# A change to a kernel

A Trainium2 kernel in raw Bass. Each change is traced through the code before it is run; then its result is given, and at the end why.

## The inputs

From the reference program:

~~~python
kernel_name = 'mk_conv_preact_d4_conv_nchw2048_r2_3e54d6'
~~~

The reference program's inputs, by name, type and shape:

~~~text
x: float32 [4, 1024, 32, 32]
L0_conv_cfc_w: float32 [1024, 3]
L0_conv_bn_w: float32 [1024]
L0_conv_bn_b: float32 [1024]
L1_conv_cfc_w: float32 [1024, 3]
L1_conv_bn_w: float32 [1024]
L1_conv_bn_b: float32 [1024]
L2_conv_cfc_w: float32 [1024, 3]
L2_conv_bn_w: float32 [1024]
L2_conv_bn_b: float32 [1024]
L3_conv_conv_w: float32 [1024, 1024, 1, 9]
L3_conv_conv_b: float32 [1024]
L3_conv_prelu_a: float32 []
~~~

## The kernel

This version passes the check below. Parts that the changes do not touch are left out, as marked.

~~~python
import concourse.bass as bass
from concourse import mybir
from contextlib import ExitStack
import itertools
def gated_norm_and_column_scan_kernel(nc, x_cols, w_t, gate_params, conv_bias, prelu_slope, out_cols):
    fp32 = mybir.dt.float32
    fp32r = mybir.dt.float32r
    bf16 = mybir.dt.bfloat16
    i32 = mybir.dt.int32
    ALU = mybir.AluOpType
    ACT = mybir.ActivationFunctionType
    AX = mybir.AxisListType
    P, CT, COLS, NH = x_cols.shape
    N = 4
    H = NH // N
    C = CT * P
    PIX = H * COLS
    LAYERS = gate_params.shape[1]
    GROUP = C // 32
    NSTAT = 3
    MEDIAN_RANK = C * NSTAT // 2 - 1
    GN_EPS = 1e-5
    BN_DIV = 1.0 / (1.0 + 1e-5) ** 0.5
    HALF = C // 2
    STEPS = 2 * (COLS - 1)
    SEARCH_LO, SEARCH_WIDTH = -149 / 256, 2.0
    MARKS = P // N
    CELLS = [32, 32, 32, 32, 16]
    ROUNDS = len(CELLS)
    STEP = [SEARCH_WIDTH / 32 ** (k + 1) for k in range(ROUNDS - 1)]
    STEP.append(STEP[-1] / CELLS[-1])
    VALUES = NSTAT * CT
    SPREAD = VALUES * P
    ACT_SHARE = SPREAD // 2
    BIG = 1e30
    COPY_COL = COLS - 4
    WARM_UPS = 11
    ctx = ExitStack()
    with ctx:
        def sb(name, shape, dt=fp32):
            return ctx.enter_context(nc.sbuf_tensor(name, shape, dt))
        def pb(name, shape, dt=fp32):
            return ctx.enter_context(nc.psum_tensor(name, shape, dt))
        def sem(name):
            return ctx.enter_context(nc.semaphore(name))
        x_sb = sb("x_sb", [P, CT, COLS, NH])
        w_hi = sb("w_hi", [P, CT, C], fp32r)
        landing = ExitStack()
        w_raw = landing.enter_context(nc.sbuf_tensor("w_raw", [P, CT, C], fp32))
# ... lines 50 to 52 left out
        ident = sb("ident", [P, P])
        a_scale = sb("a_scale", [P, N, CT])
        a_shift = sb("a_shift", [P, N, CT])
# ... lines 56 to 62 left out
        def tmp(name, shape, dt=fp32):
            return scratch.enter_context(nc.sbuf_tensor(name, shape, dt))
        bn_parts = tmp("bn_parts", [P, CT, N, 2, 6])
        half_max = tmp("half_max", [P, 2, N, CT])
        mean_div = tmp("mean_div", [P, N, CT])
        mean_var = tmp("mean_var", [P, N, CT, 2])
        stat = tmp("stat", [P, N, NSTAT, CT])
        unit = tmp("unit", [P, N, NSTAT, CT])
        tall = tmp("tall", [P, N, NSTAT, CT])
        cube = tmp("cube", [P, N, NSTAT + 1, CT])
        below_flags = tmp("below_flags", [P, SPREAD - ACT_SHARE], mybir.dt.uint8)
        params = tmp("params", [P, LAYERS, NSTAT + 2, CT])
        group_ones = tmp("group_ones", [P, P])
        ones_bf = tmp("ones_bf", [P, P], bf16)
        ones = tmp("ones", [P, P])
# ... lines 78 to 80 left out
        thr = tmp("thr", [P, ROUNDS])
        advance = tmp("advance", [P, ROUNDS])
        base = tmp("base", [P, ROUNDS + 1])
        last_step = tmp("last_step", [P, N])
        lo_by_image = tmp("lo_by_image", [P, N])
        below = tmp("below", [P, ROUNDS])
        balance = tmp("balance", [P, ROUNDS])
        excess = tmp("excess", [P, 1])
        under = tmp("under", [P, 1], bf16)
        under_steps = tmp("under_steps", [P, 2, N], bf16)
        spread = tmp("spread", [P, 2, N, VALUES])
        tops = tmp("tops", [P, 2 * N])
        middle = tmp("middle", [2 * N, 1])
        fold = tmp("fold", [2 * N, N])
        halves = tmp("halves", [2 * N, N])
        rstd = tmp("rstd", [P, 2, N, CT])
        var = tmp("var", [P, 2, N, CT])
        t1 = tmp("t1", [P, 2, N, CT])
        t2 = tmp("t2", [P, 2, N, CT])
        gate = tmp("gate", [P, N, CT])
        grow = tmp("grow", [P, N, CT])
        pull = tmp("pull", [P, N, CT])
        scaled = tmp("scaled", [P, N, CT])
        scratch.close()
        s_hi = sb("s_hi", [P, CT, NH], fp32r)
        s_lo = sb("s_lo", [P, CT, NH], fp32r)
        act_buf = sb("act_buf", [P, HALF])
        spreading = ExitStack()
        ps_values = spreading.enter_context(nc.psum_tensor("ps_values", [P, SPREAD], fp32))
# ... lines 110 to 113 left out
        ps_turn = [ps_turns[:, r * 512:(r + 1) * 512] for r in range(2)]
        ps_below = pb("ps_below", [P, 2 * 512])
        ps_group = pb("ps_group", [P, 512])
        ps_means = ps_group[:, 0:N * CT]
        ps_cell = ps_group[:, 64:65]
        ps_floors = ps_group[:, 128:128 + 2 * N]
        ps_second = pb("ps_second", [P, 512])
        ps_var = ps_second[:, 0:N * CT]
        ps_mid = ps_second[:, 64:64 + P]
        ps_med = ps_second[:, 256:256 + N]
        ps_warm = ps_below[:, 0:512]
# ... lines 125 to 135 left out
        means_asked = sem("means_asked")
        means_given = sem("means_given")
        vars_asked = sem("vars_asked")
        vars_given = sem("vars_given")
        consts_ready = sem("consts_ready")
        unit_ready = sem("unit_ready")
        dve_copied = sem("dve_copied")
        act_copied = sem("act_copied")
        pool_copied = sem("pool_copied")
        x_back = sem("x_back")
        spread_low = sem("spread_low")
# ... lines 147 to 150 left out
        act_counted = sem("act_counted")
        below_ready = sem("below_ready")
# ... lines 153 to 157 left out
        median_ready = sem("median_ready")
# ... lines 159 to 181 left out
        block = ctx.enter_context(nc.Block())
        W_LOADS = 2 * CT
        MASKS = 4
        CONSTS = 4 + ROUNDS - 1
        def w_half(tile, h):
            return tile[:, h // 2, (h % 2) * HALF:(h % 2 + 1) * HALF]
        def over_rows(v, cts=CT):
            return v[:, :, :].rearrange("p n c -> p c n").unsqueeze(3).broadcast_to([P, cts, N, H])
        def column(w, ct0=0, cts=CT):
            return x_sb[:, ct0:ct0 + cts, bass.ds(w, 1), :].rearrange("p c w m -> p c (w m)")
        def by_image(col):
            return col.rearrange("p c (n h) -> p c n h", n=N)
        waste = [t[:, :].rearrange("p (w h) -> p w h", w=COLS) for t in (ps_prods, ps_turns)]
        def vector_images(ct):
            return 2 - ct % 2
        act_passes = 1 + sum(2 * (N - vector_images(ct)) for ct in range(CT))
        def copies(k, c0):
            col = x_sb[:, c0:c0 + 4, COPY_COL + k, :].rearrange("p c (n j) -> p c n j", n=N)
            each = unit[:, :, k, c0:c0 + 4].rearrange("p n c -> p c n").unsqueeze(3).broadcast_to([P, 4, N, MARKS])
            return col, each
        act_signs = stage[:, 0:ACT_SHARE // 2].bitcast(bf16)
        stage_col = stage[:, :].rearrange("p (c m) -> p c m", c=CT)
        spare_col = column(COLS - 1)
        @block.sync
        def _(sp):
            for ct in range(CT):
                for b in range(2):
                    cols = slice(b * COLS // 2, (b + 1) * COLS // 2)
                    sp.dma_start(x_sb[:, ct, cols, :], x_cols[:, ct, cols, :]).then_inc(x_loaded[ct][b], 16)
            for ct in range(CT):
                sp.dma_start(w_raw[:, ct, :], w_t[:, ct, :]).then_inc(w_loaded[ct], 16)
# ... lines 213 to 235 left out
        def _(pool):
# ... lines 237 to 253 left out
            pool.tensor_scalar(blocks_bf[:, :], group_ones[:, :], float(GROUP), 0.0, ALU.mult, ALU.add)\
                .then_inc(consts_ready, 1)
            image_of = group_ones[:, :].rearrange("p (n j) -> p n j", n=N)[:, :, 0]
            pool.tensor_scalar(last_step[:, :], image_of, GROUP * STEP[-1], 0.0, ALU.mult, ALU.add)\
                .then_inc(consts_ready, 1)
            pool.iota(places[:, :], [[-MARKS, N]], base=1, channel_multiplier=1,
                      allow_small_or_imprecise_dtypes=True).then_inc(masks_started, 1)
            pool.wait_ge(masks_started, 4)
            pool.tensor_tensor(places[:, :], places[:, :], image_of, ALU.mult).then_inc(masks_started, 1)
            pool.wait_ge(masks_started, 5)
            pool.tensor_tensor(places[:, 0:2], places[:, 0:2], places[:, 2:4], ALU.add).then_inc(masks_started, 1)
# ... lines 265 to 288 left out
            w_halves = iter(range(W_LOADS))
            def split_low():
                for h in itertools.islice(w_halves, 1):
                    pool.wait_ge(w_hi_done, h // 2 + 1)
                    pool.tensor_tensor(w_half(w_lo, h), w_half(w_raw, h), w_half(w_hi, h).bitcast(fp32), ALU.subtract)\
                        .then_inc(w_lo_done, 1)
            for layer in range(LAYERS):
                pool.wait_ge(unit_ready, 2 * layer + 2)
                pool.tensor_copy(*copies(2, 4)).then_inc(pool_copied, 1)
                pool.wait_ge(spread_high, layer + 1)
                if layer > 0:
                    split_low()
                split_low()
                for k in range(1, ROUNDS):
                    pool.wait_ge(thr_ready, layer * (ROUNDS - 1) + k)
                    pool.tensor_tensor(base[:, k + 1:k + 2], thr[:, k:k + 1], advance[:, k:k + 1], ALU.add)\
                        .then_inc(base_ready, 1)
                    if k == ROUNDS - 1:
                        pool.wait_ge(base_ready, (layer + 1) * (ROUNDS - 1))
                        firsts = ident[:, :].rearrange("p (n j) -> p n j", n=N)[:, :, 0]
                        pool.tensor_scalar(lo_by_image[:, :], firsts, base[:, ROUNDS:ROUNDS + 1], 0.0, ALU.mult, ALU.add)\
# ... lines 310 to 319 left out
        def _(act):
# ... lines 321 to 326 left out
            def plane_sum(n, ct, func, out, **affine):
                nonlocal passes
                if passes >= 2:
                    act.wait_ge(act_summed, passes - 1)
                act.activation(waste[passes % 2], x_sb[:, ct, :, n * H:(n + 1) * H], func,
                               accum_out=out, **affine).then_inc(act_summed, 1)
                passes += 1
# ... lines 334 to 347 left out
            def split_high(count):
                for ct in itertools.islice(w_tiles, count):
                    act.wait_ge(w_loaded[ct], 16)
                    act.activation(w_hi[:, ct, :], w_raw[:, ct, :], ACT.Copy).then_inc(w_hi_done, 1)
            def count_signs(layer, k):
                act.activation(act_signs, ps_values[:, 0:ACT_SHARE], ACT.Sign, bias=thr[:, k:k + 1], scale=-1.0,
                               accum_out=balance[:, k:k + 1]).then_inc(act_counted, 1)
            split_high(3)
            act.wait_ge(consts_ready, CONSTS)
            for layer in range(LAYERS):
                act.wait_ge(unit_ready, 2 * layer + 1)
                for c0 in (0, 4):
                    act.activation(*copies(0, c0), ACT.Copy).then_inc(act_copied, 1)
                act.wait_ge(unit_ready, 2 * layer + 2)
                act.activation(*copies(2, 0), ACT.Copy).then_inc(act_copied, 1)
                act.wait_ge(spread_low, layer + 1)
                if layer > 0:
                    act.wait_ge(act_counted, layer * ROUNDS)
                count_signs(layer, 0)
                for k in range(1, ROUNDS):
                    act.wait_ge(thr_ready, layer * (ROUNDS - 1) + k)
                    act.wait_ge(act_counted, layer * ROUNDS + k)
                    count_signs(layer, k)
                act.wait_ge(logits_ready, layer + 1)
# ... lines 372 to 397 left out
        def _(pe):
            pe.wait_ge(masks_ready, MASKS)
            pe.wait_ge(consts_ready, CONSTS)
            def keep_warm(count, bank):
                for _ in range(count):
                    pe.matmul(bank[:, :], ones_bf[:, :], ones_bf[:, :].unsqueeze(1).broadcast_to([P, 4, P]), start=True, stop=True)
            pe.wait_ge(act_summed, act_passes - 4)
            keep_warm(10, ps_warm)
            for layer in range(LAYERS + 1):
                pe.wait_ge(means_asked, layer + 1)
                pe.matmul(ps_means, group_ones[:, :], stat[:, :, 0, :], start=True, stop=True)\
                    .then_inc(means_given, 1)
                keep_warm(1, ps_warm)
                pe.wait_ge(vars_asked, layer + 1)
                pe.matmul(ps_var, group_ones[:, :], t1[:, 0, :, :].rearrange("p n c -> p (n c)"),
                          start=True, stop=True).then_inc(vars_given, 1)
                if layer == LAYERS:
                    break
                keep_warm(8, ps_warm)
                for s in range(VALUES):
                    k, c = divmod(s, CT)
                    if s == 0:
                        pe.wait_ge(act_copied, 3 * layer + 1)
                    if s == 4:
                        pe.wait_ge(act_copied, 3 * layer + 2)
                    if s == 8:
                        pe.wait_ge(dve_copied, 2 * layer + 1)
                    if s == 12:
                        pe.wait_ge(dve_copied, 2 * layer + 2)
                    if s == 16:
                        pe.wait_ge(act_copied, 3 * layer + 3)
                    if s == 20:
                        pe.wait_ge(pool_copied, layer + 1)
                    last = pe.transpose(ps_values[:, s * P:(s + 1) * P], x_sb[:, c, COPY_COL + k, :], ident[:, :])
                    if s == ACT_SHARE // P - 1:
                        last.then_inc(spread_low, 1)
                last.then_inc(spread_high, 1)
                keep_warm(3, ps_second)
                for k in range(ROUNDS - 1):
                    pe.wait_ge(under_ready, layer * (ROUNDS - 1) + k + 1)
                    pe.matmul(ps_cell, blocks_bf[:, :], under[:, :], start=True, stop=True).then_inc(cells_counted, 1)
                    if k < ROUNDS - 2:
                        keep_warm(4, ps_second)
                pe.wait_ge(lo_ready, layer + 1)
                pe.matmul(ps_floors, ones[:, :], lo_by_image[:, :].unsqueeze(1).broadcast_to([P, 2, N]),
                          start=True, stop=False)
                pe.wait_ge(below_ready, layer + 1)
                pe.matmul(ps_floors, ones_bf[:, :], under_steps[:, :, :].rearrange("p u n -> p (u n)"),
                          start=False, stop=True).then_inc(floors_ready, 1)
                pe.wait_ge(tops_ready, layer + 1)
                pe.matmul(ps_mid[0:2 * N, 0:P], tops[:, :], ident[:, :], start=True, stop=True)\
                    .then_inc(tops_turned, 1)
                pe.wait_ge(median_ready, layer + 1)
                pe.matmul(ps_med, ones[0:2 * N, :], halves[:, :], start=True, stop=True)\
                    .then_inc(median_spread, 1)
                keep_warm(4, ps_warm)
            pe.wait_ge(w_lo_done, W_LOADS)
            for _ in range(WARM_UPS):
                pe.matmul(ps_warm, w_hi[:, 0, 0:P], w_hi[:, 0, 0:HALF], start=True, stop=True)
            def unit_products(c, k, between=None):
                w_cols = slice(c * HALF, (c + 1) * HALF)
                pe.matmul(ps_prod[c], s_hi[:, k, :], w_hi[:, k, w_cols], start=(k == 0), stop=False)
                if between:
                    between()
                pe.matmul(ps_prod[c], s_hi[:, k, :], w_lo[:, k, w_cols], start=False, stop=False)
                return pe.matmul(ps_prod[c], s_lo[:, k, :], w_hi[:, k, w_cols],
                                 start=False, stop=(k == CT - 1))
            def turn(r, copies):
                pe.wait_ge(raw_copied, copies)
                for j in range(2):
                    q = 2 * r + j
                    last = pe.transpose(ps_turn[r][:, j * P:(j + 1) * P], act_buf[:, q * P:(q + 1) * P], ident[:, :])
                last.then_inc(transposed, 1)
# ... lines 471 to 500 left out
        def _(dve):
            links = [0]
            def link(ins):
                links[0] += 1
                ins.then_inc(dve_link, 1)
                dve.wait_ge(dve_link, links[0])
            def rsqrt(out, a, u, v):
                link(dve.tensor_scalar(out.bitcast(i32), a.bitcast(i32), -0.5, float(0x5F3759DF), ALU.mult, ALU.add))
                for _ in range(3):
                    link(dve.tensor_tensor(u, out, out, ALU.mult))
                    link(dve.scalar_tensor_tensor(v, u, -0.5, a, ALU.mult, ALU.mult))
                    link(dve.scalar_tensor_tensor(out, v, 1.5, out, ALU.add, ALU.mult))
            group_var, plane_var = var[:, 0, :, :], var[:, 1, :, :]
            group_rstd, plane_rstd = rstd[:, 0, :, :], rstd[:, 1, :, :]
            for ct in range(CT):
# ... lines 516 to 525 left out
                                             x_sb[:, ct, cols, :].rearrange("p w (n h) -> p n w h", n=N),
                                             AX.XY, ALU.max)
            link(last)
            dve.tensor_tensor(stat[:, :, 1, :], half_max[:, 0, :, :], half_max[:, 1, :, :], ALU.max)
            dve.wait_ge(act_summed, act_passes)
            dve.tensor_copy(stat[:, :, 0, :], mean_var[:, :, :, 0]).then_inc(means_asked, 1)
            dve.tensor_scalar(plane_var, mean_var[:, :, :, 1], PIX / (PIX - 1.0), 1e-30, ALU.mult, ALU.max)
            dve.memset(a_scale[:, :, :], 1.0)
            link(dve.memset(a_shift[:, :, :], 0.0))
            dve.wait_ge(masks_ready, MASKS)
            dve.wait_ge(consts_ready, CONSTS)
            dve.wait_ge(params_loaded, 48)
            dve.wait_ge(folded, 2 * LAYERS + 2)
            dve.tensor_tensor(fold[:, :], ident[0:2 * N, 0:N], ident[0:2 * N, N:2 * N], ALU.add)
            def group_norm(layer):
                if layer > 0:
                    dve.tensor_tensor(plane_var, stat[:, :, 2, :], stat[:, :, 2, :], ALU.mult)
                dve.wait_ge(means_given, layer + 1)
                means = ps_means.rearrange("p (n c) -> p n c", n=N)
                link(dve.tensor_tensor(unit[:, :, 0:2, :], stat[:, :, 0:2, :],
                                       means.unsqueeze(2).broadcast_to([P, N, 2, CT]), ALU.subtract))
                link(dve.tensor_tensor(t2[:, 0, :, :], unit[:, :, 0, :], unit[:, :, 0, :], ALU.mult))
                dve.scalar_tensor_tensor(t1[:, 0, :, :], plane_var, (PIX - 1.0) / PIX, t2[:, 0, :, :],
                                         ALU.mult, ALU.add).then_inc(vars_asked, 1)
                if layer > 0:
                    link(dve.tensor_tensor(pull[:, :, :], pull[:, :, :], grow[:, :, :], ALU.mult))
                    dve.tensor_tensor(a_scale[:, :, :], a_scale[:, :, :], scaled[:, :, :], ALU.add)
                    link(dve.tensor_tensor(a_shift[:, :, :], a_shift[:, :, :], pull[:, :, :], ALU.add))
                link(dve.tensor_tensor(pull[:, :, :], a_shift[:, :, :], means, ALU.subtract))
                dve.wait_ge(vars_given, layer + 1)
                link(dve.tensor_scalar(group_var.rearrange("p n c -> p (n c)"), ps_var,
                                       GN_EPS, None, ALU.add))
                if layer > 0:
                    rsqrt(group_rstd, group_var, t1[:, 0, :, :], t2[:, 0, :, :])
                else:
                    both = "p a n c -> p (a n c)"
                    rsqrt(*(t[:, :, :, :].rearrange(both) for t in (rstd, var, t1, t2)))
                    link(dve.tensor_tensor(stat[:, :, 2, :], plane_var, plane_rstd, ALU.mult))
            def median(layer):
                values = unit[:, :, :, :].rearrange("p n k c -> p n (k c)")
                dve.wait_ge(spread_high, layer + 1)
                for k in range(ROUNDS):
                    if k > 0:
                        dve.wait_ge(thr_ready, layer * (ROUNDS - 1) + k)
                    link(dve.tensor_scalar(below_flags[:, :], ps_values[:, ACT_SHARE:SPREAD], thr[:, k:k + 1],
                                           ACT_SHARE / 2 - MEDIAN_RANK - 0.25, ALU.is_lt, ALU.add,
                                           accum_out=below[:, k:k + 1]))
                    dve.wait_ge(act_counted, layer * ROUNDS + k + 1)
                    if k < ROUNDS - 1:
                        dve.scalar_tensor_tensor(under[:, :], below[:, k:k + 1], -2.0, balance[:, k:k + 1],
                                                 ALU.mult, ALU.is_ge).then_inc(under_ready, 1)
                        if k > 0:
                            dve.wait_ge(base_ready, layer * (ROUNDS - 1) + k)
                        dve.wait_ge(cells_counted, layer * (ROUNDS - 1) + k + 1)
                        dve.scalar_tensor_tensor(thr[:, k + 1:k + 2], ps_cell, STEP[k], base[:, k + 1:k + 2],
                                                 ALU.mult, ALU.add).then_inc(thr_ready, 1)
                last = ROUNDS - 1
                link(dve.scalar_tensor_tensor(excess[:, :], balance[:, last:last + 1], 0.5, below[:, last:last + 1],
                                              ALU.mult, ALU.add))
                for upper in range(2):
                    ins = dve.scalar_tensor_tensor(under_steps[:, upper, :], excess[:, :].broadcast_to([P, N]),
                                                   float(upper), last_step[:, :], ALU.is_le, ALU.mult)
                ins.then_inc(below_ready, 1)
                dve.wait_ge(floors_ready, layer + 1)
                floors = ps_floors.rearrange("p (u n) -> p u n", u=2)
                each = values.unsqueeze(1).broadcast_to([P, 2, N, VALUES])
                link(dve.tensor_tensor(spread[:, :, :, :], each,
                                       floors.unsqueeze(3).broadcast_to([P, 2, N, VALUES]), ALU.is_lt))
                link(dve.scalar_tensor_tensor(spread[:, :, :, :], spread[:, :, :, :], -BIG, each,
                                              ALU.mult, ALU.subtract))
                dve.tensor_reduce(tops[:, :].rearrange("p (u n) -> p u n", u=2), spread[:, :, :, :], AX.X, ALU.max)\
                    .then_inc(tops_ready, 1)
                dve.wait_ge(tops_turned, layer + 1)
                link(dve.tensor_reduce(middle[:, :], ps_mid[0:2 * N, 0:P], AX.X, ALU.max))
                dve.tensor_scalar(halves[:, :], fold[:, :], middle[:, 0:1], -0.5, ALU.mult, ALU.mult)\
                    .then_inc(median_ready, 1)
                dve.wait_ge(median_spread, layer + 1)
            for layer in range(LAYERS):
                dve.tensor_copy(cube[:, :, NSTAT, :],
                                params[:, layer, NSTAT + 1, :].unsqueeze(1).broadcast_to([P, N, CT]))
                group_norm(layer)
                dve.tensor_tensor(unit[:, :, 0:2, :], unit[:, :, 0:2, :],
                                  group_rstd.unsqueeze(2).broadcast_to([P, N, 2, CT]), ALU.mult).then_inc(unit_ready, 1)
                dve.tensor_tensor(unit[:, :, 2, :], stat[:, :, 2, :], group_rstd, ALU.mult).then_inc(unit_ready, 1)
                dve.wait_ge(unit_ready, 2 * layer + 1)
                for c0 in (0, 4):
                    dve.tensor_copy(*copies(1, c0)).then_inc(dve_copied, 1)
                median(layer)
                link(dve.tensor_tensor(tall[:, :, :, :].rearrange("p n k c -> p n (k c)"),
                                       unit[:, :, :, :].rearrange("p n k c -> p n (k c)"),
# ... lines 616 to 620 left out
                dve.tensor_reduce(gate[:, :, :], cube[:, :, :, :].rearrange("p n k c -> p n c k"), AX.X, ALU.add)\
                    .then_inc(logits_ready, 1)
                dve.wait_ge(gates_ready, layer + 1)
                link(dve.tensor_tensor(tall[:, :, :, :], unit[:, :, :, :],
                                       gate[:, :, :].unsqueeze(2).broadcast_to([P, N, NSTAT, CT]), ALU.mult))
                dve.tensor_tensor(stat[:, :, :, :], stat[:, :, :, :], tall[:, :, :, :], ALU.add)\
                    .then_inc(means_asked, 1)
                link(dve.tensor_tensor(grow[:, :, :], gate[:, :, :], group_rstd, ALU.mult))
                dve.tensor_tensor(scaled[:, :, :], a_scale[:, :, :], grow[:, :, :], ALU.mult)
            group_norm(LAYERS)
            dve.tensor_tensor(g_scale[:, :, :], a_scale[:, :, :], group_rstd, ALU.mult).then_inc(gates_folded, 1)
            link(dve.tensor_tensor(g_shift[:, :, :], pull[:, :, :], group_rstd, ALU.mult))
            def norm_column(w, count):
                dve.tensor_tensor(by_image(column(w)), by_image(column(w)), over_rows(g_scale), ALU.mult)\
                    .then_inc(norm_scaled, 1)
                dve.wait_ge(norm_scaled, count + 1)
                dve.tensor_tensor(by_image(column(w)), by_image(column(w)), over_rows(g_shift), ALU.add)\
                    .then_inc(norm_ready, 1)
            def state_high(w, ct0, nth):
                dve.wait_ge(column_added, nth)
                dve.tensor_scalar(s_hi[:, ct0:ct0 + 2, :], column(w, ct0, 2), 1.0, None, ALU.mult)\
                    .then_inc(hi_written, 1)
            def state_low(w, ct0, nth):
                dve.wait_ge(hi_written, nth)
                dve.tensor_tensor(s_lo[:, ct0:ct0 + 2, :], column(w, ct0, 2),
                                  s_hi[:, ct0:ct0 + 2, :].bitcast(fp32), ALU.subtract).then_inc(state_ready, 1)
            def scan_step(i, w, last=False):
                for c in range(2):
                    def add_above(r):
                        y = act_buf[:, r * 256:(r + 1) * 256].rearrange("p (c m) -> p c m", c=2)
                        col = column(w, 4 * c + 2 * r, 2)
                        dve.wait_ge(biased, i * 4 + (2 * c + r + 1))
                        dve.scalar_tensor_tensor(col, y, 0.0, col, ALU.max, ALU.add).then_inc(above_added, 1)
                    def add_below(r):
                        below = ps_below[:, r * 512:r * 512 + 256].rearrange("p (c m) -> p c m", c=2)
                        col = column(w, 4 * c + 2 * r, 2)
                        dve.wait_ge(above_added, i * 4 + (2 * c + r + 1))
                        dve.wait_ge(negated, i * 4 + (2 * c + r + 1))
                        dve.scalar_tensor_tensor(col, below, neg_slope[:, 0:1], col, ALU.mult, ALU.add)\
                            .then_inc(column_added, 1)
# ... lines 661 to 679 left out
            def gated_column(nth):
                dve.wait_ge(x_again, nth * 16)
                dve.tensor_tensor(by_image(stage_col), by_image(stage_col), over_rows(a_scale), ALU.mult)\
                    .then_inc(out_scaled, 1)
                dve.wait_ge(out_scaled, nth)
                dve.tensor_tensor(by_image(stage_col), by_image(stage_col), over_rows(a_shift), ALU.add)\
                    .then_inc(out_shifted, 1)
            def output_column(w, nth, pairs):
                dve.wait_ge(state_ready, pairs)
                dve.wait_ge(out_shifted, nth)
                dve.tensor_tensor(column(w), column(w), stage_col, ALU.add).then_inc(out_ready, 1)
# ... lines 691 to 715 left out
def kernel(x, L0_conv_cfc_w, L0_conv_bn_w, L0_conv_bn_b, L1_conv_cfc_w, L1_conv_bn_w, L1_conv_bn_b,
# ... lines 717 to 735 left out
    args = [nc.dram_tensor(name, a.shape, mybir.dt.from_np(a.dtype), kind="ExternalInput").ap()
            for name, a in arrays.items()]
    out = nc.dram_tensor("out_cols", (w, p, ct * n * h), mybir.dt.float32, kind="ExternalOutput").ap()
# ... lines 739 to 742 left out
~~~

## The check

Each version is built for the chip and then run in the instruction-level simulator with its race detector on. The run must end, and the outputs must be finite and agree with the reference within bounds. A version can fail by a data race, a semaphore race, a deadlock, NaN or inf, wrong values, a read of memory that it has not written, or a refusal by the build. The simulator fills memory that was never written with NaN and refuses most reads of bytes that still belong to an earlier tile.

## Change 1, to the kernel above

~~~diff
--- before.py
+++ after.py
@@ -20,6 +20,8 @@
     NSTAT = 3
     MEDIAN_RANK = C * NSTAT // 2 - 1
     GN_EPS = 1e-5
+    FIRST_PULL, FIRST_SPAN = 0.703952253, 2.38924456
+    THIRD = 0.375
     BN_DIV = 1.0 / (1.0 + 1e-5) ** 0.5
     HALF = C // 2
     STEPS = 2 * (COLS - 1)
@@ -31,7 +33,7 @@
     STEP.append(STEP[-1] / CELLS[-1])
     VALUES = NSTAT * CT
     SPREAD = VALUES * P
-    ACT_SHARE = SPREAD // 2
+    ACT_SHARE = 25 * P // 2
     BIG = 1e30
     COPY_COL = COLS - 4
     WARM_UPS = 11
@@ -66,7 +68,8 @@
         half_max = tmp("half_max", [P, 2, N, CT])
         mean_div = tmp("mean_div", [P, N, CT])
         mean_var = tmp("mean_var", [P, N, CT, 2])
-        stat = tmp("stat", [P, N, NSTAT, CT])
+        cent = tmp("cent", [P, 1 + NSTAT, N, CT])
+        grown = tmp("grown", [P, 2, N, CT])
         unit = tmp("unit", [P, N, NSTAT, CT])
         tall = tmp("tall", [P, N, NSTAT, CT])
         cube = tmp("cube", [P, N, NSTAT + 1, CT])
@@ -81,7 +84,8 @@
         thr = tmp("thr", [P, ROUNDS])
         advance = tmp("advance", [P, ROUNDS])
         base = tmp("base", [P, ROUNDS + 1])
-        last_step = tmp("last_step", [P, N])
+        last_step = tmp("last_step", [P, 2, N])
+        ranks = tmp("ranks", [P, 2, N])
         lo_by_image = tmp("lo_by_image", [P, N])
         below = tmp("below", [P, ROUNDS])
         balance = tmp("balance", [P, ROUNDS])
@@ -92,7 +96,6 @@
         tops = tmp("tops", [P, 2 * N])
         middle = tmp("middle", [2 * N, 1])
         fold = tmp("fold", [2 * N, N])
-        halves = tmp("halves", [2 * N, N])
         rstd = tmp("rstd", [P, 2, N, CT])
         var = tmp("var", [P, 2, N, CT])
         t1 = tmp("t1", [P, 2, N, CT])
@@ -101,6 +104,7 @@
         grow = tmp("grow", [P, N, CT])
         pull = tmp("pull", [P, N, CT])
         scaled = tmp("scaled", [P, N, CT])
+        pulled = tmp("pulled", [P, N, CT])
         scratch.close()
         s_hi = sb("s_hi", [P, CT, NH], fp32r)
         s_lo = sb("s_lo", [P, CT, NH], fp32r)
@@ -114,8 +118,9 @@
         ps_turn = [ps_turns[:, r * 512:(r + 1) * 512] for r in range(2)]
         ps_below = pb("ps_below", [P, 2 * 512])
         ps_group = pb("ps_group", [P, 512])
-        ps_means = ps_group[:, 0:N * CT]
-        ps_cell = ps_group[:, 64:65]
+        ps_pair = ps_group[:, 0:2 * N * CT]
+        ps_means = ps_group[:, N * CT:2 * N * CT]
+        ps_cell = ps_group[:, 96:97]
         ps_floors = ps_group[:, 128:128 + 2 * N]
         ps_second = pb("ps_second", [P, 512])
         ps_var = ps_second[:, 0:N * CT]
@@ -182,7 +187,7 @@
         block = ctx.enter_context(nc.Block())
         W_LOADS = 2 * CT
         MASKS = 4
-        CONSTS = 4 + ROUNDS - 1
+        CONSTS = 6 + ROUNDS - 1
         def w_half(tile, h):
             return tile[:, h // 2, (h % 2) * HALF:(h % 2 + 1) * HALF]
         def over_rows(v, cts=CT):
@@ -195,10 +200,12 @@
         def vector_images(ct):
             return 2 - ct % 2
         act_passes = 1 + sum(2 * (N - vector_images(ct)) for ct in range(CT))
-        def copies(k, c0):
-            col = x_sb[:, c0:c0 + 4, COPY_COL + k, :].rearrange("p c (n j) -> p c n j", n=N)
-            each = unit[:, :, k, c0:c0 + 4].rearrange("p n c -> p c n").unsqueeze(3).broadcast_to([P, 4, N, MARKS])
+        def copies(k, c0, c1):
+            cts = c1 - c0
+            col = x_sb[:, c0:c1, COPY_COL + k, :].rearrange("p c (n j) -> p c n j", n=N)
+            each = unit[:, :, k, c0:c1].rearrange("p n c -> p c n").unsqueeze(3).broadcast_to([P, cts, N, MARKS])
             return col, each
+        SPLITS = [(0, 2), (2, 4), (4, CT)]
         act_signs = stage[:, 0:ACT_SHARE // 2].bitcast(bf16)
         stage_col = stage[:, :].rearrange("p (c m) -> p c m", c=CT)
         spare_col = column(COLS - 1)
@@ -254,8 +261,10 @@
             pool.tensor_scalar(blocks_bf[:, :], group_ones[:, :], float(GROUP), 0.0, ALU.mult, ALU.add)\
                 .then_inc(consts_ready, 1)
             image_of = group_ones[:, :].rearrange("p (n j) -> p n j", n=N)[:, :, 0]
-            pool.tensor_scalar(last_step[:, :], image_of, GROUP * STEP[-1], 0.0, ALU.mult, ALU.add)\
-                .then_inc(consts_ready, 1)
+            pool.tensor_scalar(last_step[:, :, :], image_of.unsqueeze(1).broadcast_to([P, 2, N]), GROUP * STEP[-1], 0.0,
+                               ALU.mult, ALU.add).then_inc(consts_ready, 1)
+            for upper in range(2):
+                pool.memset(ranks[:, upper, :], float(upper)).then_inc(consts_ready, 1)
             pool.iota(places[:, :], [[-MARKS, N]], base=1, channel_multiplier=1,
                       allow_small_or_imprecise_dtypes=True).then_inc(masks_started, 1)
             pool.wait_ge(masks_started, 4)
@@ -294,10 +303,9 @@
                         .then_inc(w_lo_done, 1)
             for layer in range(LAYERS):
                 pool.wait_ge(unit_ready, 2 * layer + 2)
-                pool.tensor_copy(*copies(2, 4)).then_inc(pool_copied, 1)
+                pool.tensor_copy(*copies(2, 4, CT)).then_inc(pool_copied, 1)
+                split_low()
                 pool.wait_ge(spread_high, layer + 1)
-                if layer > 0:
-                    split_low()
                 split_low()
                 for k in range(1, ROUNDS):
                     pool.wait_ge(thr_ready, layer * (ROUNDS - 1) + k)
@@ -356,10 +364,10 @@
             act.wait_ge(consts_ready, CONSTS)
             for layer in range(LAYERS):
                 act.wait_ge(unit_ready, 2 * layer + 1)
-                for c0 in (0, 4):
-                    act.activation(*copies(0, c0), ACT.Copy).then_inc(act_copied, 1)
+                for c0, c1 in SPLITS:
+                    act.activation(*copies(0, c0, c1), ACT.Copy).then_inc(act_copied, 1)
                 act.wait_ge(unit_ready, 2 * layer + 2)
-                act.activation(*copies(2, 0), ACT.Copy).then_inc(act_copied, 1)
+                act.activation(*copies(2, 0, 4), ACT.Copy).then_inc(act_copied, 1)
                 act.wait_ge(spread_low, layer + 1)
                 if layer > 0:
                     act.wait_ge(act_counted, layer * ROUNDS)
@@ -403,54 +411,58 @@
                     pe.matmul(bank[:, :], ones_bf[:, :], ones_bf[:, :].unsqueeze(1).broadcast_to([P, 4, P]), start=True, stop=True)
             pe.wait_ge(act_summed, act_passes - 4)
             keep_warm(10, ps_warm)
+            flat = "p n c -> p (n c)"
             for layer in range(LAYERS + 1):
                 pe.wait_ge(means_asked, layer + 1)
-                pe.matmul(ps_means, group_ones[:, :], stat[:, :, 0, :], start=True, stop=True)\
-                    .then_inc(means_given, 1)
-                keep_warm(1, ps_warm)
-                pe.wait_ge(vars_asked, layer + 1)
-                pe.matmul(ps_var, group_ones[:, :], t1[:, 0, :, :].rearrange("p n c -> p (n c)"),
-                          start=True, stop=True).then_inc(vars_given, 1)
+                if layer == 0:
+                    pe.matmul(ps_means, group_ones[:, :], cent[:, 1, :, :].rearrange(flat), start=True, stop=True)\
+                        .then_inc(means_given, 1)
+                    keep_warm(2, ps_warm)
+                    pe.wait_ge(vars_asked, 1)
+                    pe.matmul(ps_var, group_ones[:, :], cent[:, 0, :, :].rearrange(flat), start=True, stop=True)\
+                        .then_inc(vars_given, 1)
+                else:
+                    pe.matmul(ps_pair, group_ones[:, :], grown[:, :, :, :].rearrange("p a n c -> p (a n c)"),
+                              start=True, stop=True).then_inc(means_given, 1)
                 if layer == LAYERS:
                     break
                 keep_warm(8, ps_warm)
-                for s in range(VALUES):
-                    k, c = divmod(s, CT)
-                    if s == 0:
-                        pe.wait_ge(act_copied, 3 * layer + 1)
-                    if s == 4:
-                        pe.wait_ge(act_copied, 3 * layer + 2)
-                    if s == 8:
-                        pe.wait_ge(dve_copied, 2 * layer + 1)
-                    if s == 12:
-                        pe.wait_ge(dve_copied, 2 * layer + 2)
-                    if s == 16:
-                        pe.wait_ge(act_copied, 3 * layer + 3)
-                    if s == 20:
+                s = 0
+                for k, (c0, c1) in [(k, piece) for piece in SPLITS for k in range(2)] + [(2, (0, 4)), (2, (4, CT))]:
+                    if k == 0:
+                        pe.wait_ge(act_copied, 4 * layer + SPLITS.index((c0, c1)) + 1)
+                    elif k == 1:
+                        pe.wait_ge(dve_copied, 3 * layer + SPLITS.index((c0, c1)) + 1)
+                    elif c0 == 0:
+                        pe.wait_ge(act_copied, 4 * layer + 4)
+                    else:
                         pe.wait_ge(pool_copied, layer + 1)
-                    last = pe.transpose(ps_values[:, s * P:(s + 1) * P], x_sb[:, c, COPY_COL + k, :], ident[:, :])
-                    if s == ACT_SHARE // P - 1:
-                        last.then_inc(spread_low, 1)
+                    for c in range(c0, c1):
+                        last = pe.transpose(ps_values[:, s * P:(s + 1) * P], x_sb[:, c, COPY_COL + k, :], ident[:, :])
+                        s += 1
+                        if s == -(-ACT_SHARE // P):
+                            last.then_inc(spread_low, 1)
                 last.then_inc(spread_high, 1)
                 keep_warm(3, ps_second)
                 for k in range(ROUNDS - 1):
                     pe.wait_ge(under_ready, layer * (ROUNDS - 1) + k + 1)
                     pe.matmul(ps_cell, blocks_bf[:, :], under[:, :], start=True, stop=True).then_inc(cells_counted, 1)
-                    if k < ROUNDS - 2:
-                        keep_warm(4, ps_second)
+                    keep_warm(4, ps_second)
                 pe.wait_ge(lo_ready, layer + 1)
                 pe.matmul(ps_floors, ones[:, :], lo_by_image[:, :].unsqueeze(1).broadcast_to([P, 2, N]),
                           start=True, stop=False)
                 pe.wait_ge(below_ready, layer + 1)
                 pe.matmul(ps_floors, ones_bf[:, :], under_steps[:, :, :].rearrange("p u n -> p (u n)"),
                           start=False, stop=True).then_inc(floors_ready, 1)
+                keep_warm(4, ps_warm)
                 pe.wait_ge(tops_ready, layer + 1)
                 pe.matmul(ps_mid[0:2 * N, 0:P], tops[:, :], ident[:, :], start=True, stop=True)\
                     .then_inc(tops_turned, 1)
+                keep_warm(1, ps_warm)
                 pe.wait_ge(median_ready, layer + 1)
-                pe.matmul(ps_med, ones[0:2 * N, :], halves[:, :], start=True, stop=True)\
+                pe.matmul(ps_med, middle[:, 0:1].broadcast_to([2 * N, P]), fold[:, :], start=True, stop=True)\
                     .then_inc(median_spread, 1)
-                keep_warm(4, ps_warm)
+                keep_warm(8, ps_warm)
             pe.wait_ge(w_lo_done, W_LOADS)
             for _ in range(WARM_UPS):
                 pe.matmul(ps_warm, w_hi[:, 0, 0:P], w_hi[:, 0, 0:HALF], start=True, stop=True)
@@ -505,11 +517,14 @@
                 ins.then_inc(dve_link, 1)
                 dve.wait_ge(dve_link, links[0])
             def rsqrt(out, a, u, v):
-                link(dve.tensor_scalar(out.bitcast(i32), a.bitcast(i32), -0.5, float(0x5F3759DF), ALU.mult, ALU.add))
-                for _ in range(3):
-                    link(dve.tensor_tensor(u, out, out, ALU.mult))
-                    link(dve.scalar_tensor_tensor(v, u, -0.5, a, ALU.mult, ALU.mult))
-                    link(dve.scalar_tensor_tensor(out, v, 1.5, out, ALU.add, ALU.mult))
+                link(dve.tensor_scalar(out.bitcast(i32), a.bitcast(i32), -0.5, float(0x5F1FFFF9), ALU.mult, ALU.add))
+                link(dve.tensor_tensor(u, out, out, ALU.mult))
+                link(dve.scalar_tensor_tensor(v, u, -THIRD * FIRST_PULL, a, ALU.mult, ALU.mult))
+                link(dve.scalar_tensor_tensor(out, v, THIRD * FIRST_PULL * FIRST_SPAN, out, ALU.add, ALU.mult))
+                link(dve.tensor_tensor(u, out, out, ALU.mult))
+                link(dve.scalar_tensor_tensor(v, u, -1.0 / THIRD ** 2, a, ALU.mult, ALU.mult))
+                link(dve.scalar_tensor_tensor(u, v, 10.0 / 3.0, v, ALU.add, ALU.mult))
+                link(dve.scalar_tensor_tensor(out, u, 5.0, out, ALU.add, ALU.mult))
             group_var, plane_var = var[:, 0, :, :], var[:, 1, :, :]
             group_rstd, plane_rstd = rstd[:, 0, :, :], rstd[:, 1, :, :]
             for ct in range(CT):
@@ -526,9 +541,9 @@
                                              x_sb[:, ct, cols, :].rearrange("p w (n h) -> p n w h", n=N),
                                              AX.XY, ALU.max)
             link(last)
-            dve.tensor_tensor(stat[:, :, 1, :], half_max[:, 0, :, :], half_max[:, 1, :, :], ALU.max)
+            dve.tensor_tensor(cent[:, 2, :, :], half_max[:, 0, :, :], half_max[:, 1, :, :], ALU.max)
             dve.wait_ge(act_summed, act_passes)
-            dve.tensor_copy(stat[:, :, 0, :], mean_var[:, :, :, 0]).then_inc(means_asked, 1)
+            dve.tensor_copy(cent[:, 1, :, :], mean_var[:, :, :, 0]).then_inc(means_asked, 1)
             dve.tensor_scalar(plane_var, mean_var[:, :, :, 1], PIX / (PIX - 1.0), 1e-30, ALU.mult, ALU.max)
             dve.memset(a_scale[:, :, :], 1.0)
             link(dve.memset(a_shift[:, :, :], 0.0))
@@ -536,31 +551,44 @@
             dve.wait_ge(consts_ready, CONSTS)
             dve.wait_ge(params_loaded, 48)
             dve.wait_ge(folded, 2 * LAYERS + 2)
-            dve.tensor_tensor(fold[:, :], ident[0:2 * N, 0:N], ident[0:2 * N, N:2 * N], ALU.add)
-            def group_norm(layer):
-                if layer > 0:
-                    dve.tensor_tensor(plane_var, stat[:, :, 2, :], stat[:, :, 2, :], ALU.mult)
+            link(dve.tensor_tensor(fold[:, :], ident[0:2 * N, 0:N], ident[0:2 * N, N:2 * N], ALU.add))
+            dve.tensor_scalar(fold[:, :], fold[:, :], -0.5, None, ALU.mult)
+            def first_norm():
+                dve.wait_ge(means_given, 1)
+                means = ps_means.rearrange("p (n c) -> p n c", n=N)
+                link(dve.tensor_tensor(cent[:, 1:3, :, :], cent[:, 1:3, :, :],
+                                       means.unsqueeze(1).broadcast_to([P, 2, N, CT]), ALU.subtract))
+                link(dve.tensor_tensor(t2[:, 0, :, :], cent[:, 1, :, :], cent[:, 1, :, :], ALU.mult))
+                dve.scalar_tensor_tensor(cent[:, 0, :, :], plane_var, (PIX - 1.0) / PIX, t2[:, 0, :, :],
+                                         ALU.mult, ALU.add).then_inc(vars_asked, 1)
+                dve.tensor_scalar(pull[:, :, :], means, -1.0, None, ALU.mult)
+                dve.wait_ge(vars_given, 1)
+                link(dve.tensor_scalar(group_var.rearrange("p n c -> p (n c)"), ps_var, GN_EPS, None, ALU.add))
+                both = "p a n c -> p (a n c)"
+                rsqrt(*(t[:, :, :, :].rearrange(both) for t in (rstd, var, t1, t2)))
+                link(dve.tensor_tensor(cent[:, 3, :, :], plane_var, plane_rstd, ALU.mult))
+            def next_norm(layer):
+                by_two = grow[:, :, :].unsqueeze(1).broadcast_to([P, 2, N, CT])
+                link(dve.tensor_tensor(grow[:, :, :], gate[:, :, :], group_rstd, ALU.mult))
+                link(dve.scalar_tensor_tensor(grown[:, :, :, :], by_two, 1.0, cent[:, 0:2, :, :], ALU.add, ALU.mult))
+                dve.scalar_tensor_tensor(grown[:, 0, :, :], grow[:, :, :], 1.0, grown[:, 0, :, :], ALU.add, ALU.mult)\
+                    .then_inc(means_asked, 1)
+                dve.tensor_tensor(pulled[:, :, :], pull[:, :, :], grow[:, :, :], ALU.mult)
+                link(dve.tensor_tensor(scaled[:, :, :], a_scale[:, :, :], grow[:, :, :], ALU.mult))
+                dve.tensor_tensor(pull[:, :, :], pull[:, :, :], pulled[:, :, :], ALU.add)
+                dve.scalar_tensor_tensor(cent[:, 2:4, :, :], by_two, 1.0, cent[:, 2:4, :, :], ALU.add, ALU.mult)
                 dve.wait_ge(means_given, layer + 1)
-                means = ps_means.rearrange("p (n c) -> p n c", n=N)
-                link(dve.tensor_tensor(unit[:, :, 0:2, :], stat[:, :, 0:2, :],
-                                       means.unsqueeze(2).broadcast_to([P, N, 2, CT]), ALU.subtract))
-                link(dve.tensor_tensor(t2[:, 0, :, :], unit[:, :, 0, :], unit[:, :, 0, :], ALU.mult))
-                dve.scalar_tensor_tensor(t1[:, 0, :, :], plane_var, (PIX - 1.0) / PIX, t2[:, 0, :, :],
-                                         ALU.mult, ALU.add).then_inc(vars_asked, 1)
-                if layer > 0:
-                    link(dve.tensor_tensor(pull[:, :, :], pull[:, :, :], grow[:, :, :], ALU.mult))
-                    dve.tensor_tensor(a_scale[:, :, :], a_scale[:, :, :], scaled[:, :, :], ALU.add)
-                    link(dve.tensor_tensor(a_shift[:, :, :], a_shift[:, :, :], pull[:, :, :], ALU.add))
-                link(dve.tensor_tensor(pull[:, :, :], a_shift[:, :, :], means, ALU.subtract))
-                dve.wait_ge(vars_given, layer + 1)
-                link(dve.tensor_scalar(group_var.rearrange("p n c -> p (n c)"), ps_var,
-                                       GN_EPS, None, ALU.add))
-                if layer > 0:
-                    rsqrt(group_rstd, group_var, t1[:, 0, :, :], t2[:, 0, :, :])
-                else:
-                    both = "p a n c -> p (a n c)"
-                    rsqrt(*(t[:, :, :, :].rearrange(both) for t in (rstd, var, t1, t2)))
-                    link(dve.tensor_tensor(stat[:, :, 2, :], plane_var, plane_rstd, ALU.mult))
+                squares, means = (ps_pair.rearrange("p (a n c) -> p a n c", a=2, n=N)[:, a, :, :] for a in range(2))
+                link(dve.tensor_scalar(t2[:, 0, :, :], means, 1.0, None, ALU.mult))
+                link(dve.scalar_tensor_tensor(t1[:, 0, :, :], t2[:, 0, :, :], -1.0, t2[:, 0, :, :], ALU.mult, ALU.mult))
+                link(dve.scalar_tensor_tensor(group_var, t1[:, 0, :, :], GN_EPS, squares, ALU.add, ALU.add))
+                dve.tensor_tensor(a_scale[:, :, :], a_scale[:, :, :], scaled[:, :, :], ALU.add)
+                dve.tensor_tensor(a_shift[:, :, :], a_shift[:, :, :], pulled[:, :, :], ALU.add)
+                dve.tensor_tensor(pull[:, :, :], pull[:, :, :], means, ALU.subtract)
+                if layer < LAYERS:
+                    dve.tensor_tensor(cent[:, 1, :, :], grown[:, 1, :, :], means, ALU.subtract)
+                    dve.tensor_tensor(cent[:, 2, :, :], cent[:, 2, :, :], means, ALU.subtract)
+                rsqrt(group_rstd, group_var, t1[:, 0, :, :], t2[:, 0, :, :])
             def median(layer):
                 values = unit[:, :, :, :].rearrange("p n k c -> p n (k c)")
                 dve.wait_ge(spread_high, layer + 1)
@@ -574,6 +602,13 @@
                     if k < ROUNDS - 1:
                         dve.scalar_tensor_tensor(under[:, :], below[:, k:k + 1], -2.0, balance[:, k:k + 1],
                                                  ALU.mult, ALU.is_ge).then_inc(under_ready, 1)
+                        if layer > 0 and k == 0:
+                            dve.tensor_tensor(t1[:, 0, :, :], cent[:, 1, :, :], cent[:, 1, :, :], ALU.mult)
+                        if layer > 0 and k == 1:
+                            dve.scalar_tensor_tensor(t2[:, 0, :, :], cent[:, 3, :, :], (PIX - 1.0) / PIX,
+                                                     cent[:, 3, :, :], ALU.mult, ALU.mult)
+                        if layer > 0 and k == 2:
+                            dve.tensor_tensor(cent[:, 0, :, :], t1[:, 0, :, :], t2[:, 0, :, :], ALU.add)
                         if k > 0:
                             dve.wait_ge(base_ready, layer * (ROUNDS - 1) + k)
                         dve.wait_ge(cells_counted, layer * (ROUNDS - 1) + k + 1)
@@ -582,10 +617,8 @@
                 last = ROUNDS - 1
                 link(dve.scalar_tensor_tensor(excess[:, :], balance[:, last:last + 1], 0.5, below[:, last:last + 1],
                                               ALU.mult, ALU.add))
-                for upper in range(2):
-                    ins = dve.scalar_tensor_tensor(under_steps[:, upper, :], excess[:, :].broadcast_to([P, N]),
-                                                   float(upper), last_step[:, :], ALU.is_le, ALU.mult)
-                ins.then_inc(below_ready, 1)
+                dve.scalar_tensor_tensor(under_steps[:, :, :], ranks[:, :, :], excess[:, 0:1], last_step[:, :, :],
+                                         ALU.is_ge, ALU.mult).then_inc(below_ready, 1)
                 dve.wait_ge(floors_ready, layer + 1)
                 floors = ps_floors.rearrange("p (u n) -> p u n", u=2)
                 each = values.unsqueeze(1).broadcast_to([P, 2, N, VALUES])
@@ -596,20 +629,21 @@
                 dve.tensor_reduce(tops[:, :].rearrange("p (u n) -> p u n", u=2), spread[:, :, :, :], AX.X, ALU.max)\
                     .then_inc(tops_ready, 1)
                 dve.wait_ge(tops_turned, layer + 1)
-                link(dve.tensor_reduce(middle[:, :], ps_mid[0:2 * N, 0:P], AX.X, ALU.max))
-                dve.tensor_scalar(halves[:, :], fold[:, :], middle[:, 0:1], -0.5, ALU.mult, ALU.mult)\
-                    .then_inc(median_ready, 1)
+                dve.tensor_reduce(middle[:, :], ps_mid[0:2 * N, 0:P], AX.X, ALU.max).then_inc(median_ready, 1)
                 dve.wait_ge(median_spread, layer + 1)
             for layer in range(LAYERS):
                 dve.tensor_copy(cube[:, :, NSTAT, :],
                                 params[:, layer, NSTAT + 1, :].unsqueeze(1).broadcast_to([P, N, CT]))
-                group_norm(layer)
-                dve.tensor_tensor(unit[:, :, 0:2, :], unit[:, :, 0:2, :],
-                                  group_rstd.unsqueeze(2).broadcast_to([P, N, 2, CT]), ALU.mult).then_inc(unit_ready, 1)
-                dve.tensor_tensor(unit[:, :, 2, :], stat[:, :, 2, :], group_rstd, ALU.mult).then_inc(unit_ready, 1)
+                if layer == 0:
+                    first_norm()
+                else:
+                    next_norm(layer)
+                dve.tensor_tensor(unit[:, :, 0:2, :].rearrange("p n k c -> p k n c"), cent[:, 1:3, :, :],
+                                  group_rstd.unsqueeze(1).broadcast_to([P, 2, N, CT]), ALU.mult).then_inc(unit_ready, 1)
+                dve.tensor_tensor(unit[:, :, 2, :], cent[:, 3, :, :], group_rstd, ALU.mult).then_inc(unit_ready, 1)
                 dve.wait_ge(unit_ready, 2 * layer + 1)
-                for c0 in (0, 4):
-                    dve.tensor_copy(*copies(1, c0)).then_inc(dve_copied, 1)
+                for c0, c1 in SPLITS:
+                    dve.tensor_copy(*copies(1, c0, c1)).then_inc(dve_copied, 1)
                 median(layer)
                 link(dve.tensor_tensor(tall[:, :, :, :].rearrange("p n k c -> p n (k c)"),
                                        unit[:, :, :, :].rearrange("p n k c -> p n (k c)"),
@@ -621,13 +655,7 @@
                 dve.tensor_reduce(gate[:, :, :], cube[:, :, :, :].rearrange("p n k c -> p n c k"), AX.X, ALU.add)\
                     .then_inc(logits_ready, 1)
                 dve.wait_ge(gates_ready, layer + 1)
-                link(dve.tensor_tensor(tall[:, :, :, :], unit[:, :, :, :],
-                                       gate[:, :, :].unsqueeze(2).broadcast_to([P, N, NSTAT, CT]), ALU.mult))
-                dve.tensor_tensor(stat[:, :, :, :], stat[:, :, :, :], tall[:, :, :, :], ALU.add)\
-                    .then_inc(means_asked, 1)
-                link(dve.tensor_tensor(grow[:, :, :], gate[:, :, :], group_rstd, ALU.mult))
-                dve.tensor_tensor(scaled[:, :, :], a_scale[:, :, :], grow[:, :, :], ALU.mult)
-            group_norm(LAYERS)
+            next_norm(LAYERS)
             dve.tensor_tensor(g_scale[:, :, :], a_scale[:, :, :], group_rstd, ALU.mult).then_inc(gates_folded, 1)
             link(dve.tensor_tensor(g_shift[:, :, :], pull[:, :, :], group_rstd, ALU.mult))
             def norm_column(w, count):
~~~

### Trace

1. Hunks in order.
 - Constants: new `FIRST_PULL`, `FIRST_SPAN`, `THIRD`; `ACT_SHARE` 1536 → 1600.
 - SBUF: `stat` and `halves` go; `cent`, `grown`, `ranks`, `pulled` come; `last_step` grows to [P, 2, N].
 - PSUM: `ps_pair` is `ps_group` columns 0–63, `ps_means` 32–63, `ps_cell` 96.
 - `CONSTS` 8 → 10; `copies(k, c0, c1)`; `SPLITS`.
 - Pool: `last_step`, `ranks`, `split_low` moved.
 - ACT: four copies a layer.
 - PE: paired means matmul, new transpose order, more `keep_warm`, `middle` as the stationary operand.
 - DVE: new `rsqrt`, `first_norm`, `next_norm`, filler work in `median`, `under_steps` in one instruction.

2. Sizes. CT is 8, since `copies` used halves (0, 4) with `VALUES` 24 and `SPREAD` 3072. `act_signs` takes 800 fp32 columns of `stage`, viewed elsewhere as CT × NH = 1024, so it fits. `below_flags` is 1472 bytes, matching columns 1600–3071. SBUF grows by about half a KiB a partition; the total cannot be formed from the printed lines.

3. Counting. ACT yields balance = 2·count − 1600, and DVE adds `ACT_SHARE / 2 - MEDIAN_RANK - 0.25` = 800 − 1535 − 0.25. The half balance plus `below` is then total − 1535.25, as before. The value order in `ps_values` changed, but only counts are taken.

4. Copy semaphores. ACT increments `act_copied` three times over `SPLITS` and once for `copies(2, 0, 4)`: layer 0 gives 1–4, layer 1 gives 5–8. PE waits for `4 * layer + index + 1` and `4 * layer + 4`. DVE gives 3 a layer and PE waits for `3 * layer + index + 1`. The pieces yield s = 0–3, 4–7, 8–15, 16–19, 20–23, which is 24 transposes. `spread_low` fires once, at s = ceil(1600/128) = 13, covering columns 0–1663, so every byte ACT reads is written.

5. Does 1600 break bank separation? With 512 columns a bank, 1600 lies in bank 3 of `ps_values` (1536–2047). ACT reads 1536–1599 there and DVE reads 1600–2047. PE also writes transposes 13–15 (1664–2047) after `spread_low`. No semaphore orders these pairs, though their bytes are disjoint. The Trainium skill's PSUM page says that two engines in one bank and quadrant at once collide, reads included, and asks for guarding by bank.

6. Would they meet in time? ACT walks upward and reaches 1536 only about 1.28 µs after starting, at 1.2 GHz. Transposes 13–15 belong to a piece whose waits are already met, so they follow at once. In rounds k ≥ 1 both readers start from the same `thr_ready`: DVE leaves bank 3 after 448 elements, near 0.47 µs, before ACT arrives. In round 0 DVE starts at `spread_high`, and its overlap with ACT's tail depends on how long transposes 13–23 take. The byte ranges are race free; the bank overlap stays an open risk.

7. `keep_warm` placement. Fourteen banks would be needed without overlay, so `ps_below` may share banks with `ps_values`; lines 110–113 are left out. Does the new `keep_warm(4, ps_warm)` after `floors_ready` spoil counting? It follows `pe.wait_ge(below_ready, ...)`, which comes after DVE's last count and its `act_counted` wait. All readers of `ps_values` are done. The added `keep_warm(4, ps_second)` precedes the `ps_mid` write and follows reads of `ps_var`. The two accumulating `ps_floors` matmuls have nothing between them in `ps_group`.

8. `first_norm`. `cent[:, 1]` and `cent[:, 2]` are written, followed by linked instructions, before the subtraction. PE's read of `cent[:, 1]` ends at `means_given`. `cent[:, 0]` gets variance plus squared centred mean, and PE reads it after `vars_asked`. `cent[:, 3]` is linked before use.

9. `next_norm`. With g = `grow`, a centred statistic becomes (1+g)·cent; `grown[:, 0]` receives (1+g)² times the mean square. Means are now relative to the old mean, so `pull + pulled - means` equals the new shift minus the new mean. Variance is squares − means² + eps. Read-after-write pairs: `grow` linked; `grown` linked before its second factor; `pulled` precedes linked `scaled`; `cent[:, 2:4]` precedes three links. `t2` is copied from PSUM first, and later instructions have one PSUM input each. `grown` is rewritten only after the former `means_given`.

10. `means_asked`: 1 from setup, then one in each `next_norm`, reaching LAYERS + 1. `vars_asked` is used once, and PE asks for it only at layer 0. No orphan wait remains on the printed lines.

11. Filler in `median`: t1 at k = 0, t2 at k = 1, sum at k = 2. k runs 0–3 on this branch, and each later round begins with a wait on `thr_ready` and a linked count. `cent[:, 0]` is complete long before the next `next_norm`. The `cent[:, 3]` term squared times (PIX−1)/PIX restores the plane variance.

12. `rsqrt`. The first step gives T·y1 with T = 0.375. Then v = −a·y1² = −r, u = r² − 10r/3, and (u+5)·T·y1 = y1(15 − 10r + 3r²)/8, the third-order step. Every instruction is linked. The arithmetic is right.

13. Constants. Two memsets of `ranks` raise `consts_ready` by two, matching 6 + 4. `ranks >= excess` equals the old `excess <= upper`. `fold` is linked, then scaled by −0.5. `middle` broadcast as lhsT [8, 128] against `fold` [8, 4] gives the old product. A zero step in a free dim is an ordinary element step, and dim 0 is unchanged.

14. Pool. Both `split_low` calls now run in layer 0 too. In layer 1 they reach h = 6 and 7, needing `w_hi_done` of 4, which the old order also needed there before its `base_ready`. No new cycle appears. The iterator bounds the total.

15. Weighing. Arithmetic, counts, links and handshakes close. The riskiest new access is ACT's read of columns 1536–1599 beside DVE and PE in bank 3. The bytes are kept apart by `ACT_SHARE` and by `spread_low` at s = 13, and ACT comes to that bank last in its stream. If the detector judges by bank alone, this would be a data race met at layer 0, round 0. The forecast is a narrow pass.

Verdict before the run: it passes the check (chance of passing: 56 in 100).

### Result

The version failed with a data race.

~~~text
PsumBankConflict: PSUM bank conflict (core 0): Activation READ(ps_values) and the earlier PE WRITE(ps_values) both use PSUM bank 3, partitions 0-31, and nothing orders them: the earlier instruction is PE instruction #38 and engine Activation is only synchronized with PE instructions through #35.
Prior Instruction I-564 :  PE Matmult out=[dt.float32@ps_values_set+1920:[[3072, 128], [1, 128]]] in=[dt.float32@ident_set:[[128, 128], [1, 128]], dt.float32@x_sb_set+32384:[[32768, 128], [1, 128]]] start_tensor_calc=True stop_tensor_calc=True is_transpose=True tile_size=(128, 128) tile_position=(0, 0) 
Current Instruction I-384 : ACT Activation wait:S[spread_low]>=1 out=[dt.bfloat16@stage_set:[[2048, 128], [1, 1600]], dt.float32@balance_set:[[5, 128], [1, 1]]] in=[dt.float32@ps_values_set:[[3072, 128], [1, 1600]], dt.float32@thr_set:[[5, 128], [1, 1]], -1, 0] func=ActivationFunctionType.Sign  update:S[act_counted]++1
~~~

## Trying a fix

Step 5 found it. PE #38 writes offset 1920, transpose 15; `spread_low` orders ACT only through #35, transpose 12, and its 1600 columns end inside bank 3. Delaying `spread_low` would leave DVE sharing bank 3, so `ACT_SHARE` must end on a bank boundary: 1536.

~~~diff
--- before.py
+++ after.py
@@ -34,5 +34,5 @@
     VALUES = NSTAT * CT
     SPREAD = VALUES * P
-    ACT_SHARE = 25 * P // 2
+    ACT_SHARE = SPREAD // 2
     BIG = 1e30
     COPY_COL = COLS - 4
~~~

ACT then reads banks 0-2 alone and DVE banks 3-5. `spread_low` fires at s = 12, after columns 0-1535, and the later transposes start in bank 3. The rank offset and the sizes of `act_signs` and `below_flags` follow `ACT_SHARE`. What remains is a second fault hidden behind layer 0's count: the broadcast `middle` operand, the new `next_norm` or a left-out line. The printed handshakes close, so a pass is likely. Chance of passing: 85 in 100.

The patched version passed the check.

The run confirms that the split at column 1536 closes the fault, and that nothing else in the change fails the check; it was not run on a chip. The patch cures: neither PE's transposes after `spread_low` nor DVE's counts touch a bank that ACT reads. It gives up ACT's 64 extra columns. The cause's "must end on a bank boundary" is too strong: semaphores ordering both pairs in bank 3 could have kept 1600.

## Why change 1 failed

A PSUM bank holds 512 fp32 columns, and the check asks for an order between engines by bank and partitions, not by bytes. The old `ACT_SHARE = SPREAD // 2` fell on a bank edge, which protected these lines. The Trainium skill's PSUM page calls two engines in one bank and quadrant at once a hardware error. On a chip, PE's transposes 13–15 or DVE's unordered reads might meet ACT's tail in round 0; whether they collide depends on timing (not run).

The trace in hindsight. Step 6 went wrong. Step 5 had the exact pair, "PE also writes transposes 13–15 (1664–2047) after `spread_low`", and the rule of guarding by bank. Step 6 then asked "Would they meet in time?" and answered it only with estimated times: "The byte ranges are race free; the bank overlap stays an open risk." The check counts accesses that nothing orders, so timing could not close the question.

Step 15 named the right failure and then forecast against it. Its "handshakes close" did not hold either, since `spread_low` covers PE only through transpose 12.

To carry over. When a change moves the split of a PSUM tensor between engines, check that the split still falls on a 512-column fp32 bank edge. If it does not, require that semaphores order the accesses of every two engines that touch the same 32-partition quadrant of the split bank, and do not let disjoint bytes or estimated times stand in for it.
